# A change to a kernel

A Trainium2 kernel in raw Bass. Each change is traced through the code before it is run; then its result is given, and at the end why.

## The inputs

From the reference program:

~~~python
kernel_name = 'mk_vit_tower_d1_tok_img1024_r4_ce68cd'
~~~

The reference program's inputs, by name, type and shape:

~~~text
x: float32 [16, 256, 64, 2]
L0_tok_log_dt: float32 [256]
L0_tok_inv_A_real: float32 [256, 64]
L0_tok_A_imag: float32 [256, 64]
L0_tok_B_ri: float32 [256, 64, 2]
L0_attn_norm1_g: float32 [256]
L0_attn_norm1_b: float32 [256]
L0_attn_qkv_w: float32 [768, 256]
L0_attn_proj_w: float32 [256, 256]
L0_attn_proj_b: float32 [256]
L0_attn_norm2_g: float32 [256]
L0_attn_norm2_b: float32 [256]
L0_attn_fc1_w: float32 [1024, 256]
L0_attn_fc1_b: float32 [1024]
L0_attn_fc2_w: float32 [256, 1024]
L0_attn_fc2_b: float32 [256]
L0_ffn_Wq: float32 [256, 256]
L0_ffn_routers: float32 [255, 256]
L0_ffn_leaf_keys: float32 [256, 256]
L0_ffn_leaf_values: float32 [256, 256]
L0_ffn_Wout_w: float32 [256, 256]
L0_ffn_Wout_b: float32 [256]
~~~

## The kernel

This version passes the check below. Parts that the changes do not touch are left out, as marked.

~~~python
from contextlib import ExitStack
import concourse.bass as bass
from concourse import mybir
ALU = mybir.AluOpType
ACT = mybir.ActivationFunctionType
F32 = mybir.dt.float32
F32R = mybir.dt.float32r
P = 128
B, H, N, L = 16, 256, 64, 256
D = L
KD = D // P
HALVES = H // P
# ... lines 13 to 15 left out
NA = 8
ND = 4
SH = NA * NE
CH = 16
EX = NE - 1
CHUNKS = H // CH
PAIRS = CHUNKS // 2
LOGS = 8
HEADS, HD = 16, 16
HPB = P // HD
QW = P + HPB
HID = 1024
JH = HID // P
TT = 4
GT = TT * P
GROUPS = B * H // GT
LAST = GROUPS - 1
HT = 256
STEPS = 2 * GROUPS
FIRST = 12
SINGLE = 10
SPREAD = STEPS - 5
STATS = {5: (8,), 6: (9,), 7: (10, 11), 8: (12,), 9: (13,), 10: (14,), 11: (15,)}
LEVELS = 8
# ... lines 40 to 46 stand in the diff
POOL_TABLES = 1 + 2 * 6
CREDIT = 64
def vit_tower(nc, logdt, inv_ar, a_im, b_ri, c_ri, n1g, n1b, qkvT, projT, proj_b, n2g, n2b, fc1T, fc1_b,
              fc2T, fc2_b, wq, routersT, leafT, woutT, wout_b, consts, out):
    with ExitStack() as ctx:
        def size(shape):
            n = 4
            for s in shape[1:]:
                n *= s
            return -(-n // 32) * 32
        cursor = [-(-nc.sbuf_base // 32) * 32]
        def sb(name, shape, dt=F32):
            t = nc.alloc_sbuf_tensor_at(name, shape, dt, offset=cursor[0])
            cursor[0] += size(shape)
            return t
        def ps(name, shape):
            return ctx.enter_context(nc.psum_tensor(name, shape, F32))
        sems = []
        paces = ctx.enter_context(nc.semaphore("paces"))
        def sem(name):
            s = ctx.enter_context(nc.semaphore(name))
            return s
        def lsem(name):
            s = sem(name)
# ... lines 71 to 82 left out
        Er = sb("Er", [P, H, EX])
        Ei = sb("Ei", [P, H, EX])
        XY = sb("XY", [P, H, 2, NA])
        X, Y = XY[:, :, 0, :], XY[:, :, 1, :]
        U = sb("U", [P, 2, ND - 1, H])
# ... lines 88 to 92 left out
        ui = sb("ui", [P, ND - 1, H])
# ... lines 94 to 138 left out
        pwb = sb("pwb", [P, 3, 2, H])
        tE = sb("tE", [P, H, 3])
        pw = sb("pw", [P, 3, 2, H])
        phase1_end = max(phase1_end, cursor[0])
        cursor[0] = tables_at
        ldt = sb("ldt", [P, H])
        iar = sb("iar", [P, H])
        aim = sb("aim", [P, H])
        btab = sb("btab", [P, 2, H])
        base = sb("base", [P, 11, H])
# ... lines 149 to 182 left out
        PS = ps("PS", [P, 8, 512])
        def bank(b, w=512):
            return PS[:, b, 0:w]
        h0s = nc.dram_tensor("h0_scratch", [H, B, ND, SH], F32, kind="Internal").ap()
        qs = nc.dram_tensor("q_scratch", [KD, P, GROUPS, GT], F32, kind="Internal").ap()
        ld_exp, ld_aim, ld_b = sem("ld_exp"), sem("ld_aim"), sem("ld_b")
        ld_qkv, ld_const, ld_w2 = sem("ld_qkv"), sem("ld_const"), sem("ld_w2")
        act_tab, dve_set, pool_set, pe_set = sem("act_tab"), sem("dve_set"), sem("pool_set"), sem("pe_set")
# ... lines 191 to 227 left out
        def last_bank(s):
            return PS[:, (0, 1, 4, 5)[s % 4], 0:HT]
# ... lines 230 to 235 left out
        def last_out(h):
            return PS[:, 2 + h, :].rearrange("p (t d) -> p t d", t=2)
        def last_turned(h, k):
            return PS[:, 2, k * HT:(k + 1) * HT] if h == 0 else PS[:, (3, 2)[k], 0:HT]
        def last_rows(h, t):
            return PS[:, (0, 1, 4, 5)[2 * h + t], 0:D]
        def image(s, i):
            return 2 * (s % GROUPS) + i
        def kv_bank(i):
            return (1, 6)[i]
        def sums_bank(c):
            return 7 if c % 2 and c not in (5, 7) else 0
        def sums_before(c):
            return max([x for x in range(c) if sums_bank(x) == sums_bank(c)], default=-1)
        def power(j):
            if j < 3:
                return [pw[:, j, x, :] for x in range(2)]
            if j < 6:
                return [pwb[:, j - 3, x, :] for x in range(2)]
            return [U[:, 0, j - 6, :], ui[:, j - 6, :]]
        def apart(eng):
            eng.sem_inc(paces, 1)
        def three(pe, dst, ah, al, bh, bl, start, stop, **kw):
            pe.matmul(dst, ah, bh, start=start, stop=False, **kw)
            pe.matmul(dst, al, bh, start=False, stop=False, **kw)
            return pe.matmul(dst, ah, bl, start=False, stop=stop, **kw)
        @block.sync
# ... lines 263 to 270 stand in the diff
            sp.dma_start(const[:, :], consts).then_inc(ld_const, 16)
            for n, v in enumerate((n1g, n1b, n2g, n2b)):
                sp.dma_start(nrm[:, n, :], v).then_inc(ld_const, 16)
            sp.dma_start(fc1bias[:, :], fc1_b).then_inc(ld_const, 16)
            sp.dma_start(qkvraw[:, :, :], qkvT.rearrange("(k p) o -> p k o", p=P)).then_inc(ld_qkv, 16)
            for s in sems:
                sp.sem_inc(s, CREDIT)
            def load_c(it, par):
                n = 2 * it + par
                sp.wait_ge(c0done, CREDIT + n - 1)
                sp.wait_ge(wdone, CREDIT + 2 * n - 3)
                sp.dma_start(craw[:, par, 0, :, :], c_ri[:, :, bass.ds(n * CH, CH), :].rearrange(
                    "r n h c -> (r n) h c")).then_inc(cld[par], 16)
                sp.wait_ge(wdone, CREDIT + 2 * (n - 1))
                for r in range(2):
                    sp.dma_start(craw[r * N:(r + 1) * N, par, 1, :, :],
                                 c_ri[1 - r, :, bass.ds(n * CH, CH), :]).then_inc(crossld[par], 16)
            def load_h0(s):
                half, g = s // GROUPS, s % GROUPS
                sp.dma_start(h0[:, half, 2 * g:2 * g + 2, :],
                             h0s[half * P:(half + 1) * P, 2 * g:2 * g + 2].rearrange(
                                 "h c d a -> h c (d a)")).then_inc(h0ld[s], 16)
            def store_h0(n):
                sp.wait_ge(tokout, CREDIT + n + 1)
                sp.dma_start(h0s[n * CH:(n + 1) * CH].rearrange("(g f) c d a -> (f c d) g a", f=2),
                             tokev[:, n % 2, :, :]).then_inc(h0st[n % 2], 16)
            def store_q(s):
                sp.wait_ge(qdone, CREDIT + s + 1)
                x = slice(s // GROUPS * HT, (s // GROUPS + 1) * HT)
                sp.dma_start(qs[:, :, s % GROUPS, x].rearrange("k p x -> p k x"), qe[:, s % 2, :, :]).then_inc(qst[s % 2], 16)
            def load_weight(dst, src):
                sp.dma_start(dst, src.rearrange("(k p) o -> p k o", p=P)).then_inc(ld_w2, 16)
            for par in range(2):
                load_c(0, par)
            sp.wait_ge(pool_set, 1)
# ... lines 306 to 311 left out
            for par in range(2):
                sp.wait_ge(h0st[par], CREDIT + 16 * (PAIRS // 2))
# ... lines 314 to 325 left out
            for par in range(2):
                sp.wait_ge(h0st[par], CREDIT + 16 * PAIRS)
# ... lines 328 to 334 left out
            sp.wait_ge(dve_set, DVE_W1)
            sp.wait_ge(act_set, 4)
            for dst, src in ((pbias, proj_b), (fc2bias, fc2_b), (woutbias, wout_b)):
                sp.dma_start(dst[:, :], src.unsqueeze(0).to_broadcast([P, D])).then_inc(ld_bias, 16)
            def load_q(g):
                sp.wait_ge(attmm, CREDIT + g)
                for k in range(KD):
                    sp.dma_start(qf[:, k, :, :].rearrange("p t x -> p (t x)"),
                                 qs[k, :, bass.ds(g, 1), :].rearrange("p o x -> p (o x)")).then_inc(qfd, 16)
            def store_out(g):
                sp.wait_ge(outdone, CREDIT + 2 * (g + 1))
                for half in range(HALVES):
                    sp.dma_start(out[bass.ds(2 * g, 2), half * P:(half + 1) * P, :].rearrange("c p d -> p c d"),
                                 outb[:, 2 * half:2 * half + 2, :]).then_inc(outst, 16)
            for k in range(2):
                sp.wait_ge(qst[k], CREDIT + 16 * (GROUPS // 2 + 1))
# ... lines 351 to 357 left out
            for k in range(2):
                sp.wait_ge(qst[k], CREDIT + 16 * GROUPS)
            load_q(2)
            with sp.Fori(2, GROUPS - 1) as g:
# ... lines 362 to 365 left out
            for half in range(HALVES):
                sp.wait_ge(zout[half], CREDIT + 1)
                sp.dma_start(out[2 * LAST, half * P:(half + 1) * P, :], x2[:, 2 * half, :]).then_inc(outst, 16)
            sp.wait_ge(outst, CREDIT + 32 * LAST + 32)
            sp.wait_ge(lastst, 32)
        @block.gpsimd
        def _(pool):
            count = [0]
            def link(ins):
                count[0] += 1
                ins.then_inc(pool_set, 1)
                pool.wait_ge(pool_set, count[0])
            link(pool.memset(routraw[:, :, LEAVES - 1:LEAVES], 0.0))
            def rotated(outr, outi, ar, ai, br, bi, t):
                link(pool.tensor_tensor(outr, ar, br, ALU.mult))
                link(pool.tensor_tensor(t, ai, bi, ALU.mult))
                link(pool.tensor_tensor(outr, outr, t, ALU.subtract))
                link(pool.tensor_tensor(outi, ar, bi, ALU.mult))
                link(pool.tensor_tensor(t, ai, br, ALU.mult))
                link(pool.tensor_tensor(outi, outi, t, ALU.add))
            pool.wait_ge(dve_set, DVE_POWERS)
# ... lines 387 to 389 left out
            wr, wi = (pw[:, 2, x, :].unsqueeze(2).to_broadcast([P, H, 3]) for x in range(2))
            def shifted(half):
                hs = slice(half * P, (half + 1) * P)
                rotated(Er[:, hs, 4:7], Ei[:, hs, 4:7], Er[:, hs, 0:3], Ei[:, hs, 0:3], wr[:, hs, :], wi[:, hs, :],
# ... lines 394 to 396 left out
            def rotate(it, par):
                n = 2 * it + par
                pool.wait_ge(tokmm, CREDIT + n - 1)
                for x, w in enumerate((Wa, Wb)):
# ... lines 401 to 404 left out
                    c = craw[:, par, x, :, :].unsqueeze(1).to_broadcast([P, ND - 1, CH, B])
                    u = U[:, x, :, bass.ds(n * CH, CH)].unsqueeze(3).to_broadcast([P, ND - 1, CH, B])
                    apart(pool)
                    pool.tensor_tensor(w[:, par, :, :, 1:ND].rearrange("p h c d -> p d h c"), c, u,
                                       ALU.mult).then_inc(wdone, 1)
            def scales(s):
# ... lines 411 to 413 left out
                pool.tensor_scalar(pst[:, 0, :], v, EPS, None, ALU.add).then_inc(r1done, 1)
                pool.tensor_scalar(pst[:, 1, :], v, 1.0 + EPS, EPS * EPS, ALU.mult, ALU.add).then_inc(r1done, 1)
# ... lines 416 to 438 left out
            def rows(bias):
                return bias[:, :].unsqueeze(1).to_broadcast([P, TT, D])
            def add_proj_bias(g):
                pool.wait_ge(x1done, CREDIT + 4 * (g + 1))
                pool.tensor_tensor(x1[:, :, :], x1[:, :, :], rows(pbias), ALU.add).then_inc(x1b, 1)
            def rstd(g, stats, per, mv, pst, used, uses, done):
# ... lines 445 to 447 left out
                pool.tensor_scalar(pst[:, 0, :], mv[:, :, 1], EPS, None, ALU.add).then_inc(done, 1)
# ... lines 449 to 451 left out
                pool.tensor_tensor(pst[:, 3, :], pst[:, 2, :], pst[:, 1, :], ALU.mult).then_inc(done, 1)
            def residual(g):
# ... lines 454 to 459 left out
                pool.tensor_tensor(r_, h, x, ALU.add).then_inc(r2done, 1)
                pool.wait_ge(r2done, CREDIT + 2 * g + 1)
                apart(pool)
                pool.tensor_tensor(r, r, rows(fc2bias), ALU.add).then_inc(r2done, 1)
            def out_bias(g):
                pool.wait_ge(h1done, CREDIT + 11 * (g + 1))
                pool.wait_ge(outdone, CREDIT + 2 * g)
                pool.tensor_tensor(o1[:, :, :], h1[:, :, :], rows(woutbias), ALU.add).then_inc(o1done, 1)
# ... lines 468 to 477 left out
            turn(0, True, False)
            for k in range(2):
                pool.wait_ge(qst[k], CREDIT + 16 * GROUPS)
            turn(1, True, True)
            with pool.Fori(2, GROUPS) as it:
                turn(it, True, True)
            residual(LAST)
            def last_rstd(h):
                x = last_tiles(h)
                pool.wait_ge(zh1[h], CREDIT + 5)
                pool.wait_ge(x4done, CREDIT + 4 * LAST)
                pool.tensor_scalar(pst4[:, 0, x], mv4[:, x, 1], 4.0, 4.0 * EPS, ALU.mult, ALU.add).then_inc(zv4[h], 1)
                pool.wait_ge(zv4[h], CREDIT + 1)
                pool.tensor_tensor(pst4[:, 1, x], pst4[:, 0, x], halfpow[:, 0, x], ALU.pow).then_inc(zv4[h], 1)
            def last_out_bias(h):
                x = last_tiles(h)
                pool.wait_ge(zh1[h], CREDIT + 1)
                pool.wait_ge(outdone, CREDIT + 2 * LAST)
                pool.tensor_tensor(o1[:, x, :], h1[:, x, :], woutbias[:, :].unsqueeze(1).to_broadcast([P, 2, D]),
                                   ALU.add).then_inc(zo1[h], 1)
            last_rstd(0)
            last_rstd(1)
            last_out_bias(0)
# ... lines 501 to 506 stand in the diff
            act.wait_ge(ld_exp, 16 * 3)
            act.activation(base[:, 0, :], ldt[:, :], ACT.Exp).then_inc(act_tab, 1)
            act.activation(base[:, 1, :], iar[:, :], ACT.Exp).then_inc(act_tab, 1)
            act.wait_ge(dve_set, 9)
            act.activation(t0, zi, ACT.Square).then_inc(act_tab, 1)
            act.wait_ge(dve_set, 10)
            act.activation(den, omz, ACT.Square).then_inc(act_tab, 1)
            act.wait_ge(ld_b, 16 * 4)
            act.activation(X[:, :, 0], btab[:, 0, :], ACT.Copy, scale=sgn[:, 1:2]).then_inc(b_out, 1)
            act.activation(Y[:, :, 0], btab[:, 1, :], ACT.Copy, scale=-2.0).then_inc(b_out, 1)
            act.wait_ge(dve_set, DVE_Z)
            act.activation(PS[:, 0, 0:H], pw[:, 0, 0, :], ACT.Square).then_inc(act_tab, 1)
            act.activation(m, pw[:, 0, 1, :], ACT.Square).then_inc(act_tab, 1)
            act.wait_ge(dve_set, DVE_Z + 3)
            for j in range(1, LOGS - 1):
                act.wait_ge(act_tab, 6 + 2 * (j - 1))
                act.activation(base[:, 10 - j % 2, :], base[:, 9 + j % 2, :], ACT.Square).then_inc(act_tab, 1)
# ... lines 524 to 529 stand in the diff
                               ACT.Copy).then_inc(pw_out, 1)
            for e, j in ((0, 0), (1, 1), (3, 2)):
                for x, t in enumerate((Er, Ei)):
# ... lines 533 to 539 stand in the diff
            act.activation(qkvh[:, :, :], qkvraw[:, :, :], ACT.Copy).then_inc(act_set, 1)
            def operands(n):
                act.wait_ge(cld[n % 2], CREDIT + 16 * (n // 2 + 1))
                act.wait_ge(tokmm, CREDIT + n - 1)
                act.activation(Wa[:, n % 2, :, :, 0], craw[:, n % 2, 0, :, :], ACT.Copy).then_inc(c0done, 1)
                act.activation(M[:, n % 2, :, :, 0], X[:, n * CH:(n + 1) * CH, :], ACT.Copy).then_inc(m0done, 1)
            def tables(n):
                act.wait_ge(vdone, CREDIT + 3 * n - 4 + (3 if n > SINGLE else 0))
                act.activation(bank(7, D), XY[:, n * CH:(n + 1) * CH, :, :].rearrange("p h x a -> p (h x a)"),
                               ACT.Copy).then_inc(xyld, 1)
            def token_row(n):
                act.wait_ge(h0st[n % 2], CREDIT + 16 * (n // 2))
                act.wait_ge(tokmm, CREDIT + n + 1)
                b = 0 if n >= SINGLE else n % 2
                act.activation(tokev[:, n % 2, :, :].rearrange("p g a -> p (g a)"), bank(b), ACT.Copy).then_inc(
                    tokout, 1)
            def paired_operands(it, par):
                n = 2 * it + par
                act.wait_ge(cld[par], CREDIT + 16 * (it + 1))
                act.wait_ge(tokmm, CREDIT + n - 1)
                act.activation(Wa[:, par, :, :, 0], craw[:, par, 0, :, :], ACT.Copy).then_inc(c0done, 1)
            def paired_tables(it, par):
                n = 2 * it + par
                act.wait_ge(vdone, CREDIT + 3 * n - 4)
                act.activation(bank(7 - par, D),
                               XY[:, bass.ds(n * CH, CH), :, :].rearrange("p h x a -> p (h x a)"),
                               ACT.Copy).then_inc(xyld, 1)
            def m_unshifted(it, par):
# ... lines 568 to 570 left out
                act.activation(M[:, par, :, :, 0], X[:, bass.ds(n * CH, CH), :], ACT.Copy).then_inc(m0done, 1)
            def token_out(it, par):
# ... lines 573 to 575 left out
                act.activation(tokev[:, par, :, :].rearrange("p g a -> p (g a)"), bank(par), ACT.Copy).then_inc(
# ... lines 577 to 582 left out
            def y_high(s):
                act.wait_ge(yT, CREDIT + s + 1)
                act.wait_ge(kvmm, CREDIT + 2 * (s - 1))
                for k in range(KD):
                    y = PS[:, 4, k * HT:(k + 1) * HT]
                    act.activation(y, y, ACT.Identity, bias=nrm[:, 1, k:k + 1], scale=nrm[:, 0, k:k + 1]).then_inc(
                        yaff, 1)
                act.wait_ge(yaff, CREDIT + KD * (s + 1))
                act.activation(yh[:, s % 2, :, :].rearrange("p k x -> p (k x)"), bank(4), ACT.Copy).then_inc(yhd, 1)
# ... lines 592 to 597 left out
            def kv_parts(s, i):
# ... lines 599 to 602 left out
                act.activation(ke[:, i, :], PS[:, b, 0:D], ACT.Exp).then_inc(kvact, 1)
                act.activation(kr[:, i, :], PS[:, b, 0:D], ACT.Relu).then_inc(kvact, 1)
# ... lines 605 to 609 left out
                act.activation(v, PS[:, b, D:2 * D].rearrange("p (k c) -> p k c", k=KD), ACT.Copy).then_inc(kvact, 1)
            act.wait_ge(dve_set, DVE_U)
# ... lines 612 to 627 left out
            act.activation(b1add[:, :], PS[:, 0, 0:JH], ACT.Copy).then_inc(b1copied, 1)
            act.activation(routraw[:, :, :].rearrange("p k x -> p (k x)"), bank(4), ACT.Copy).then_inc(staged, 1)
            act.activation(leafraw[:, :, :].rearrange("p k x -> p (k x)"), bank(5), ACT.Copy).then_inc(staged, 1)
# ... lines 631 to 661 left out
            act.activation(projh[:, :, :], projraw[:, :, :], ACT.Copy).then_inc(act_set, 1)
            act.wait_ge(staged, 2)
            act.activation(gateh[:, :, :], routraw[:, :, :], ACT.Copy).then_inc(act_set, 1)
            step(CHUNKS - FIRST + 1)
            act.activation(leafh[:, :, :], leafraw[:, :, :], ACT.Copy, scale=2.0 ** -LEVELS).then_inc(act_set, 1)
            for s in range(CHUNKS - FIRST + 2, SPREAD):
                step(s)
            def high(dst, b, made, g, used, uses, done):
                act.wait_ge(made, CREDIT + g + 1)
                act.wait_ge(used, CREDIT + uses)
                for k in range(KD):
                    act.activation(dst(k), bank(b + k), ACT.Copy).then_inc(done, 1)
            def gelu(g, j):
# ... lines 675 to 679 left out
                act.activation(gh[:, j % 2, :], bank(j % 2), ACT.Copy).then_inc(gact, 1)
            def remake_x1(g):
                act.wait_ge(x2done, CREDIT + 11 * g)
                for t in range(TT):
                    m, r = (mr[:, x, t // 2, bass.ds(2 * g + t % 2, 1)] for x in range(2))
                    h = h0[:, t // 2, bass.ds(2 * g + t % 2, 1), :].rearrange("p o d -> p (o d)")
                    act.activation(x1[:, t, :], h, ACT.Identity, bias=m, scale=r).then_inc(x1done, 1)
            def normalize(dst, x, pst, g, scale, used, uses, done):
                act.wait_ge(scale, CREDIT + 3 * (g + 1))
                act.wait_ge(used, CREDIT + uses)
                for t in range(TT):
                    act.activation(dst[:, t, :], x[:, t, :], ACT.Identity, bias=pst[:, 3, t:t + 1],
                                   scale=pst[:, 1, t:t + 1]).then_inc(done, 1)
            def turn(it, a, m, f):
# ... lines 694 to 710 left out
                if f:
                    act.wait_ge(gtmm, CREDIT + it - 1)
                    act.wait_ge(tree, CREDIT + 16 * (it - 2))
                    for b in range(2):
                        act.activation(th[:, 2 * b:2 * b + 2, :], bank(6 + b), ACT.Tanh, scale=0.5).then_inc(
# ... lines 716 to 727 left out
            act.wait_ge(dve_set, DVE_W1)
# ... lines 729 to 732 left out
            act.activation(fc1h[:, 0, :], fc1raw[:, 0, :], ACT.Copy, scale=nrm[:, 2, 0:1]).then_inc(act_set, 1)
            step(SPREAD + 2)
            act.activation(fc1h[:, 1, :], fc1raw[:, 1, :], ACT.Copy, scale=nrm[:, 2, 1:2]).then_inc(act_set, 1)
            act.activation(fc2h[:, :, :], fc2raw[:, :, :], ACT.Copy).then_inc(act_set, 1)
# ... lines 737 to 747 left out
            def last_gelu(s):
# ... lines 749 to 756 left out
                act.activation(last_slot(gh, s), last_bank(s), ACT.Copy).then_inc(lga, 1)
            def normalize_tiles(first):
                act.wait_ge(v4done, CREDIT + 3 * LAST)
                act.wait_ge(x4T, CREDIT + LAST - 1)
                for t in (first, first + 1):
                    act.activation(x4[:, t, :], h1[:, t, :], ACT.Identity, bias=pst4[:, 3, t:t + 1],
                                   scale=pst4[:, 1, t:t + 1]).then_inc(x4done, 1)
            def tanh():
                act.wait_ge(gtmm, CREDIT + LAST)
                act.wait_ge(tree, CREDIT + 16 * (LAST - 1))
                for b in range(2):
                    act.activation(th[:, 2 * b:2 * b + 2, :], bank(6 + b), ACT.Tanh, scale=0.5).then_inc(thdone, 1)
            def last_centered(h):
                act.wait_ge(zh1[h], CREDIT + 6)
                act.wait_ge(x4T, CREDIT + LAST)
                for t in (2 * h, 2 * h + 1):
                    act.activation(x4[:, t, :], h1[:, t, :], ACT.Identity, bias=pst4[:, 2, t:t + 1],
                                   scale=1.0).then_inc(zx4[h], 1)
            def last_x4_high(h):
                act.wait_ge(gtmm, CREDIT + LAST)
                if h == 0:
                    act.wait_ge(zxT[h], CREDIT + 1)
                    act.activation(last_x(x4Th, h), last_out(h), ACT.Copy).then_inc(zxh[h], 1)
                else:
                    for k in range(KD):
                        act.wait_ge(zxT[h], CREDIT + k + 1)
                        act.activation(x4Th[:, k, HT:2 * HT], last_turned(h, k), ACT.Copy).then_inc(zxh[h], 1)
            def last_tanh(h):
                act.wait_ge(zv4[h], CREDIT + 2)
                act.wait_ge(tree, CREDIT + 16 * LAST)
                for t in range(2):
                    act.wait_ge(zgt[h], CREDIT + t + 1)
                    act.activation(th[:, 2 * h + t, :], last_rows(h, t), ACT.Tanh,
                                   scale=pst4[:, 1, 2 * h + t:2 * h + t + 1]).then_inc(zth[h], 1)
            def last_leaf_high(h):
                act.wait_ge(lvmm, CREDIT + LAST)
                if h == 0:
                    act.wait_ge(zlT[h], CREDIT + 1)
                    act.activation(last_x(lTh, h), last_out(h), ACT.Copy).then_inc(zlh[h], 1)
                else:
                    for k in range(KD):
                        act.wait_ge(zlT[h], CREDIT + k + 1)
                        act.activation(lTh[:, k, HT:2 * HT], last_turned(h, k), ACT.Copy).then_inc(zlh[h], 1)
# ... lines 800 to 833 left out
        def _(dve):
            count = [0]
            def link(ins):
                count[0] += 1
                ins.then_inc(dve_set, 1)
                dve.wait_ge(dve_set, count[0])
            def tt(out_, a, b, op):
                link(dve.tensor_tensor(out_, a, b, op))
            link(dve.memset(sgn[0:N, 0:1], -1.0))
            link(dve.memset(sgn[N:P, 0:1], 1.0))
            link(dve.memset(sgn[0:N, 1:2], 2.0))
            link(dve.memset(sgn[N:P, 1:2], -2.0))
            link(dve.memset(ones[:, :], 1.0))
            link(dve.memset(halfpow[:, :, :], -0.5))
            link(dve.memset(Wb[:, :, :, :, 0], 0.0))
            dve.wait_ge(act_tab, 2)
            dt, ea = base[:, 0, :], base[:, 1, :]
            zr, zi, omz, t0, den, t1, nr = (base[:, k, :] for k in range(2, 9))
            link(dve.scalar_tensor_tensor(zr, ea, -0.5, dt, ALU.mult, ALU.mult))
            dve.wait_ge(ld_aim, 16 * 2)
            link(dve.scalar_tensor_tensor(zi, aim[:, :], 0.5, dt, ALU.mult, ALU.mult))
            link(dve.tensor_scalar(omz, zr, -1.0, 1.0, ALU.mult, ALU.add))
            link(dve.scalar_tensor_tensor(nr, zr, 1.0, omz, ALU.add, ALU.mult))
            dve.wait_ge(act_tab, 4)
            tt(den, den, t0, ALU.add)
            tt(nr, nr, t0, ALU.subtract)
            link(dve.reciprocal(t1, den))
            tt(pw[:, 0, 0, :], nr, t1, ALU.mult)
            link(dve.scalar_tensor_tensor(pw[:, 0, 1, :], zi, 2.0, t1, ALU.mult, ALU.mult))
            assert count[0] == DVE_Z, count[0]
            link(dve.scalar_tensor_tensor(pw[:, 1, 1, :], pw[:, 0, 0, :], 2.0, pw[:, 0, 1, :], ALU.mult, ALU.mult))
            dve.wait_ge(act_tab, 6)
            tt(pw[:, 1, 0, :], PS[:, 0, 0:H], base[:, 9, :], ALU.subtract)
            tt(base[:, 10, :], PS[:, 0, 0:H], base[:, 9, :], ALU.add)
            for j in range(1, LOGS - 1):
                (wr, wi), (dr, di) = power(j), power(j + 1)
                link(dve.scalar_tensor_tensor(di, wr, 2.0, wi, ALU.mult, ALU.mult))
# ... lines 871 to 895 stand in the diff
                dve.wait_ge(vdone, CREDIT + 3 * n)
                xy = PS[:, b, 0:D].rearrange("p (h x a) -> p h x a", h=CH, x=2)
                Ma = PS[:, 2:4, :].rearrange("p b x -> p (b x)")[:, 0:CH * NA * EX].rearrange(
                    "p (h a e) -> p h a e", h=CH, a=NA)
                for r, (e, to) in enumerate(((Er, Ma), (Ei, Mb[:, :, :, :]))):
                    x = xy[:, :, r, :].unsqueeze(3).to_broadcast([P, CH, NA, EX])
                    w = e[:, bass.ds(n * CH, CH), :].unsqueeze(2).to_broadcast([P, CH, NA, EX])
                    dve.tensor_tensor(to, x, w, ALU.mult).then_inc(vdone, 1)
            def product_sums(n, par):
                dve.wait_ge(tokmm, CREDIT + n - 1)
                dve.wait_ge(vdone, CREDIT + 3 * n + 2)
                Ma = PS[:, 2:4, :].rearrange("p b x -> p (b x)")[:, 0:CH * NA * EX].rearrange(
                    "p (h a e) -> p h a e", h=CH, a=NA)
                dve.tensor_tensor(M[:, par, :, :, 1:NE], Ma, Mb[:, :, :, :], ALU.add).then_inc(vdone, 1)
            dve.wait_ge(pool_set, POOL_TABLES)
            with dve.Fori(0, PAIRS // 2) as it:
                for par in range(2):
                    products(2 * it + par, 7 - par)
                    product_sums(2 * it + par, par)
            dve.wait_ge(pool_set, POOL_TABLES + 6)
            for n in range(CHUNKS // 2, SINGLE):
                products(n, 7 - n % 2)
                product_sums(n, n % 2)
            def tile(s, i):
# ... lines 920 to 927 left out
            def norm1_apply(s):
# ... lines 929 to 931 left out
                for i in range(2):
                    dve.tensor_scalar(xh[:, s % 2 * 2 + i, :], tile(s, i), mv1[:, s, i, 0:1],
                                      pst1[:, s, 3, i:i + 1], ALU.subtract, ALU.mult).then_inc(xh1, 1)
                m, r = (mr[:, x, s // GROUPS, image(s, 0):image(s, 0) + 2] for x in range(2))
                r1 = pst1[:, s, 2, :]
                dve.scalar_tensor_tensor(m, mv1[:, s, :, 0], -1.0, r1, ALU.mult, ALU.mult).then_inc(xh1, 1)
                dve.tensor_copy(r, r1).then_inc(xh1, 1)
            def y_low(s):
                dve.wait_ge(kvmm, CREDIT + 2 * (s - 1))
                dve.wait_ge(yhd, CREDIT + s + 1)
                dve.tensor_tensor(yl[:, s % 2, :, :].rearrange("p k x -> p (k x)"), bank(4),
                                  yh[:, s % 2, :, :].rearrange("p k x -> p (k x)").bitcast(F32),
                                  ALU.subtract).then_inc(yld, 1)
            def q_elu(s):
                dve.wait_ge(qact, CREDIT + 2 * (s + 1))
                q = qe[:, s % 2, :, :]
                dve.scalar_tensor_tensor(q, q, 1.0, qr[:, :, :], ALU.min, ALU.add).then_inc(qdone, 1)
            def k_elu(s, i):
# ... lines 950 to 957 left out
                dve.scalar_tensor_tensor(k, e, 1.0, r, ALU.min, ALU.add).then_inc(kdone, 1)
            def kv_mask(c):
                dve.wait_ge(ksmm, CREDIT + c + 1)
                new = PS[:, sums_bank(c), 0:KD * (P + 1)].rearrange("p (k x) -> p k x", k=KD)
                m = kvm[:, c, :, :]
                dve.tensor_tensor(m[:, :, 0:P], new[:, :, 0:P], mask.unsqueeze(1).to_broadcast([P, KD, P]),
                                  ALU.mult).then_inc(kvdone, 1)
                dve.tensor_tensor(m[:, :, P:QW], new[:, :, P:P + 1].to_broadcast([P, KD, HPB]),
                                  mask8.unsqueeze(1).to_broadcast([P, KD, HPB]), ALU.mult).then_inc(kvdone, 1)
# ... lines 967 to 969 left out
            one = ones[:, 0:1].unsqueeze(1)
            link(dve.tensor_copy(vt[:, :, :, P], one.to_broadcast([P, 2, KD])))
            link(dve.tensor_copy(vt0[:, :, :, P], one.to_broadcast([P, B, KD])))
            dve.wait_ge(act_set, 1)
            tt(qkvl[:, :, :], qkvraw[:, :, :], qkvh[:, :, :].bitcast(F32), ALU.subtract)
            dve.wait_ge(ld_const, 16 * 6)
            dve.wait_ge(b1copied, 1)
            tt(fc1bias[:, :], fc1bias[:, :], b1add[:, :], ALU.add)
# ... lines 978 to 1016 left out
            tt(projl[:, :, :], projraw[:, :, :], projh[:, :, :].bitcast(F32), ALU.subtract)
            step(CHUNKS - FIRST + 1)
            dve.wait_ge(act_set, 4)
            tt(gatel[:, :, :], routraw[:, :, :], gateh[:, :, :].bitcast(F32), ALU.subtract)
            link(dve.scalar_tensor_tensor(leafl[:, :, :], leafraw[:, :, :], 2.0 ** -LEVELS,
                                          leafh[:, :, :].bitcast(F32), ALU.mult, ALU.subtract))
# ... lines 1023 to 1025 left out
            def attention(g, banks=(4, 5, 6)):
# ... lines 1027 to 1029 left out
                for b in range(3):
                    n = min(3, TT * KD - 3 * b)
                    r = PS[:, banks[b], 0:n * QW].rearrange("p (r x) -> p r x", x=QW)
                    dve.tensor_scalar(zden[:, 3 * b:3 * b + n, :], r[:, :, P:QW], EPS_ATTN, None,
                                      ALU.add).then_inc(attdone, 1)
# ... lines 1035 to 1039 left out
                for b in range(3):
                    n = min(3, TT * KD - 3 * b)
                    r = PS[:, banks[b], 0:n * QW].rearrange("p (r x) -> p r x", x=QW)
                    dve.tensor_tensor(regions[:, 3 * b:3 * b + n, :].rearrange("p r (h e) -> p r h e", h=HPB),
                                      r[:, :, 0:P].rearrange("p r (h e) -> p r h e", h=HPB),
                                      zrec[:, 3 * b:3 * b + n, :].unsqueeze(3).to_broadcast([P, n, HPB, HD]),
                                      ALU.mult).then_inc(attdone, 1)
            def low(dst, high, b, used, uses, hdone, g, done, ks=range(KD)):
                dve.wait_ge(used, CREDIT + uses)
                for k in ks:
                    dve.wait_ge(hdone, CREDIT + KD * g + k + 1)
                    dve.tensor_tensor(dst(k), bank(b + k), high(k).bitcast(F32), ALU.subtract).then_inc(done, 1)
            def stats(x, bst, mv, pst, done, k):
# ... lines 1053 to 1061 left out
                dve.tensor_scalar(pst[:, 2, :], mv[:, :, 0], -1.0, None, ALU.mult).then_inc(done, 1)
            def residual2(g, bank0=4):
# ... lines 1064 to 1067 left out
                for b in range(2):
                    dve.tensor_tensor(x2[:, 2 * b:2 * b + 2, :], PS[:, bank0 + b, :].rearrange("p (t d) -> p t d", t=2),
                                      x1[:, 2 * b:2 * b + 2, :], ALU.add).then_inc(x2done, 1)
                stats(x2, bst2, mv2, pst2, x2done, CREDIT + 11 * g + 2)
            def gelu_low(g, j):
# ... lines 1073 to 1075 left out
                dve.tensor_tensor(gl[:, j % 2, :], bank(j % 2), gh[:, j % 2, :].bitcast(F32),
                                  ALU.subtract).then_inc(gldone, 1)
            def leaf_probabilities(g, first, last):
                k = CREDIT + 16 * g
                if first == 0:
# ... lines 1081 to 1083 left out
                    dve.tensor_scalar(lpA[:, :, 1:2], th[:, :, 0:1], 1.0, None, ALU.add).then_inc(tree, 1)
                    dve.tensor_scalar(lpA[:, :, 0:1], th[:, :, 0:1], -1.0, 1.0, ALU.mult, ALU.add).then_inc(
                        tree, 1)
                for level in range(max(first, 1), last):
# ... lines 1088 to 1092 left out
                    dve.scalar_tensor_tensor(pairs[:, :, :, 1], th[:, :, n - 1:2 * n - 1], 1.0, nodes,
                                             ALU.add, ALU.mult).then_inc(tree, 1)
                    dve.wait_ge(tree, k + 2 * level + 1)
                    dve.scalar_tensor_tensor(pairs[:, :, :, 0], nodes, 2.0, pairs[:, :, :, 1],
                                             ALU.mult, ALU.subtract).then_inc(tree, 1)
            def finish(g):
# ... lines 1099 to 1101 left out
                for b in range(2):
                    dve.tensor_tensor(outb[:, 2 * b:2 * b + 2, :],
                                      PS[:, 6 + b, :].rearrange("p (t d) -> p t d", t=2),
                                      o1[:, 2 * b:2 * b + 2, :], ALU.add).then_inc(outdone, 1)
            def after_mlp(g, more):
# ... lines 1107 to 1111 left out
                for b in range(2):
                    dve.tensor_tensor(h1[:, 2 * b:2 * b + 2, :], PS[:, 2 + b, :].rearrange("p (t d) -> p t d", t=2),
                                      r[:, 2 * b:2 * b + 2, :], ALU.add).then_inc(h1done, 1)
# ... lines 1115 to 1161 left out
            link(dve.scalar_tensor_tensor(fc1l[:, 0, :], fc1raw[:, 0, :], nrm[:, 2, 0:1], fc1h[:, 0, :].bitcast(F32),
                                          ALU.mult, ALU.subtract))
# ... lines 1164 to 1166 left out
            link(dve.scalar_tensor_tensor(fc1l[:, 1, :], fc1raw[:, 1, :], nrm[:, 2, 1:2], fc1h[:, 1, :].bitcast(F32),
                                          ALU.mult, ALU.subtract))
            step(SPREAD + 3)
            for j in range(2):
                w = slice(j * JH // 2, (j + 1) * JH // 2)
                tt(fc2l[:, w, :], fc2raw[:, w, :], fc2h[:, w, :].bitcast(F32), ALU.subtract)
# ... lines 1173 to 1186 left out
            def last_gelu_low(s):
# ... lines 1188 to 1192 left out
                dve.tensor_tensor(last_slot(gl, s), last_bank(s), last_slot(gh, s).bitcast(F32),
                                  ALU.subtract).then_inc(lgl, 1)
            def last_h1(h):
# ... lines 1196 to 1200 left out
                dve.tensor_tensor(h1[:, x, :], last_out(h), r2[:, LAST % 2, x, :], ALU.add).then_inc(zh1[h], 1)
# ... lines 1202 to 1208 left out
                if h == 0:
                    dve.tensor_scalar(pst4[:, 2, x], mv4[:, x, 0], -1.0, None, ALU.mult).then_inc(zh1[h], 1)
                else:
                    dve.wait_ge(x4T, CREDIT + LAST)
                    for t in (2 * h, 2 * h + 1):
                        dve.tensor_scalar(x4[:, t, :], h1[:, t, :], mv4[:, t, 0:1], None,
                                          ALU.subtract).then_inc(zx4[h], 1)
            def last_x4_low(h):
                dve.wait_ge(gtmm, CREDIT + LAST)
                if h == 0:
                    dve.wait_ge(zxh[h], CREDIT + 1)
                    dve.tensor_tensor(last_x(x4Tl, h), last_out(h), last_x(x4Th, h).bitcast(F32),
                                      ALU.subtract).then_inc(zxl[h], 1)
                else:
                    for k in range(KD):
                        dve.wait_ge(zxh[h], CREDIT + k + 1)
                        dve.tensor_tensor(x4Tl[:, k, HT:2 * HT], last_turned(h, k), x4Th[:, k, HT:2 * HT].bitcast(F32),
                                          ALU.subtract).then_inc(zxl[h], 1)
            def last_tree(h, first, last):
                x = last_tiles(h)
                done = ztr[h]
                if first == 0:
                    dve.wait_ge(zth[h], CREDIT + 2)
                    dve.wait_ge(lT, CREDIT + LAST)
                    dve.tensor_scalar(lpA[:, x, 1:2], th[:, x, 0:1], 1.0, None, ALU.add).then_inc(done, 1)
                    dve.tensor_scalar(lpA[:, x, 0:1], th[:, x, 0:1], -1.0, 1.0, ALU.mult, ALU.add).then_inc(done, 1)
                for level in range(max(first, 1), last):
# ... lines 1236 to 1240 left out
                    dve.scalar_tensor_tensor(pairs[:, :, :, 1], th[:, x, n - 1:2 * n - 1], 1.0, nodes,
                                             ALU.add, ALU.mult).then_inc(done, 1)
                    dve.wait_ge(done, CREDIT + 2 * level + 1)
                    dve.scalar_tensor_tensor(pairs[:, :, :, 0], nodes, 2.0, pairs[:, :, :, 1],
                                             ALU.mult, ALU.subtract).then_inc(done, 1)
            def last_leaf_low(h):
                dve.wait_ge(lvmm, CREDIT + LAST)
                if h == 0:
                    dve.wait_ge(zlh[h], CREDIT + 1)
                    dve.tensor_tensor(last_x(lTl, h), last_out(h), last_x(lTh, h).bitcast(F32),
                                      ALU.subtract).then_inc(zll[h], 1)
                else:
                    for k in range(KD):
                        dve.wait_ge(zlh[h], CREDIT + k + 1)
                        dve.tensor_tensor(lTl[:, k, HT:2 * HT], last_turned(h, k), lTh[:, k, HT:2 * HT].bitcast(F32),
                                          ALU.subtract).then_inc(zll[h], 1)
            def last_finish(h):
                dve.wait_ge(zo1[h], CREDIT + 1)
                for t in range(2):
                    dve.wait_ge(zlv[h], CREDIT + t + 1)
                    dve.tensor_tensor(x2[:, 2 * h + t, :], last_rows(h, t), o1[:, 2 * h + t, :],
                                      ALU.add).then_inc(zout[h], 1)
# ... lines 1263 to 1293 left out
        def _(pe):
            def tokens(n, par, b):
# ... lines 1296 to 1299 left out
                for i in range(CH):
                    rows = slice(64 * (i % 2), 64 * (i % 2) + 64)
                    dst = PS[rows, b, (i // 2) * SH:(i // 2 + 1) * SH]
# ... lines 1303 to 1306 left out
            def transposes(src, b, done):
                for k in range(KD):
                    for t in range(TT):
                        mm = pe.transpose(PS[:, b + k, t * P:(t + 1) * P], src[:, t, k * P:(k + 1) * P], ident)
                mm.then_inc(done, 1)
            def y_transposes(s):
                pe.wait_ge(xh1, CREDIT + 4 * s + 2)
                pe.wait_ge(yld, CREDIT + s)
                for k in range(KD):
                    for i in range(2):
                        mm = pe.transpose(PS[:, 4, k * HT + i * P:k * HT + (i + 1) * P],
                                          xh[:, s % 2 * 2 + i, k * P:(k + 1) * P], ident)
                mm.then_inc(yT, 1)
            def q_products(s):
# ... lines 1321 to 1323 left out
                for o in range(KD):
                    w = slice(o * P, (o + 1) * P)
                    for k in range(KD):
                        mm = three(pe, PS[:, 5, o * HT:(o + 1) * HT], qkvh[:, k, w], qkvl[:, k, w], yh[:, s % 2, k, :],
                                   yl[:, s % 2, k, :], k == 0, k == KD - 1)
                mm.then_inc(qmm, 1)
            def kv_products(s, i):
                x = slice(i * P, (i + 1) * P)
                pe.wait_ge(kvact, CREDIT + 3 * (2 * s + i - 1))
                for k in range(KD):
                    mm = three(pe, bank(kv_bank(i)), yh[:, s % 2, k, x], yl[:, s % 2, k, x], qkvh[:, k, D:3 * D],
                               qkvl[:, k, D:3 * D], k == 0, k == KD - 1)
                mm.then_inc(kvmm, 1)
            def kv_sums(c):
                i = c % 2
                pe.wait_ge(kdone, CREDIT + B + c + 1)
                pe.wait_ge(kvact, CREDIT + 3 * (B + c + 1))
                pe.wait_ge(kvdone, CREDIT + 2 * (sums_before(c) + 1))
                for half in range(HALVES):
                    for k in range(KD):
                        key = (kvm[:, c, k, 0:P], kt[:, i, k * P:(k + 1) * P])[half]
                        value = (vt0[:, c, k, :], vt[:, i, k, :])[half]
                        mm = pe.matmul(PS[:, sums_bank(c), k * (P + 1):(k + 1) * (P + 1)], key, value,
                                       start=half == 0 and k == 0, stop=half == 1, skip_group_check=True)
                mm.then_inc(ksmm, 1)
            pe.wait_ge(ld_w2, 16 * 7)
            pe.wait_ge(pool_set, 1)
            pe.wait_ge(ld_const, 16 * 6)
            pe.wait_ge(dve_set, DVE_POWERS)
            for o in range(KD):
                for k in range(KD):
                    mm = pe.matmul(PS[:, 4, o * LEAVES:(o + 1) * LEAVES], wqraw[:, k, o * P:(o + 1) * P],
                                   routraw[:, k, :], start=k == 0, stop=k == KD - 1)
            mm.then_inc(pe_set, 1)
            for o in range(KD):
                for k in range(KD):
                    mm = pe.matmul(PS[:, 5, o * D:(o + 1) * D], leafraw[:, k, o * P:(o + 1) * P], woutraw[:, k, :],
                                   start=k == 0, stop=k == KD - 1)
            mm.then_inc(pe_set, 1)
            for j in range(JH):
                for k in range(KD):
                    mm = pe.matmul(PS[:, 0, j:j + 1], fc1raw[:, k, j * P:(j + 1) * P], nrm[:, 3, k:k + 1],
                                   start=k == 0, stop=k == KD - 1)
            mm.then_inc(pe_set, 1)
            pe.wait_ge(b1copied, 1)
            with pe.Fori(0, SINGLE // 2) as it:
                for par in range(2):
                    pe.wait_ge(tokout, CREDIT + 2 * it + par - 1)
                    tokens(2 * it + par, par, par)
            pe.wait_ge(staged, 2)
            for n in range(SINGLE, CHUNKS):
                s = n - FIRST
                if s == 0:
                    pe.wait_ge(dve_set, DVE_ALL)
                if s + 1 >= 0:
                    y_transposes(s + 1)
# ... lines 1380 to 1400 left out
            def attention(g, banks=(4, 5, 6)):
# ... lines 1402 to 1404 left out
                for t in range(TT):
                    for k in range(KD):
                        r = t * KD + k
                        kv = kvm[:, bass.ds(2 * g + t % 2, 1), k, :].rearrange("p o x -> p (o x)")
                        mm = pe.matmul(PS[:, banks[r // 3], (r % 3) * QW:(r % 3 + 1) * QW], qf[:, k, t, :], kv,
                                       start=True, stop=True)
                mm.then_inc(attmm, 1)
            def rows_out(b, ah, al, wh, wl, done, tiles=range(TT)):
                for t in tiles:
                    x = slice(t * P, (t + 1) * P)
                    for k in range(KD):
                        mm = three(pe, PS[:, b + t // 2, (t % 2) * D:(t % 2 + 1) * D], ah[:, k, x], al[:, k, x],
# ... lines 1417 to 1431 left out
            def fc2(g, j):
# ... lines 1433 to 1437 left out
                for t in range(TT):
                    x = slice(t * P, (t + 1) * P)
                    mm = three(pe, PS[:, 2 + t // 2, (t % 2) * D:(t % 2 + 1) * D], gh[:, j % 2, x],
# ... lines 1441 to 1504 left out
            pe.wait_ge(dve_set, DVE_W1)
# ... lines 1506 to 1521 left out
            pe.wait_ge(dve_set, DVE_W2)
# ... lines 1523 to 1624 left out
def kernel(**inputs):
# ... lines 1626 to 1634 left out
    laid = [
        ("logdt", a["L0_tok_log_dt"]),
        ("inv_ar", a["L0_tok_inv_A_real"].T),
# ... lines 1638 to 1664 left out
    out = nc.dram_tensor("out_tokens", (B, H, D), F32, kind="ExternalOutput").ap()
# ... lines 1666 to 1668 left out
~~~

## The check

Each version is built for the chip and then run in the instruction-level simulator with its race detector on. The run must end, and the outputs must be finite and agree with the reference within bounds. A version can fail by a data race, a semaphore race, a deadlock, NaN or inf, wrong values, a read of memory that it has not written, or a refusal by the build. The simulator fills memory that was never written with NaN and refuses most reads of bytes that still belong to an earlier tile.

## Change 1, to the kernel above

~~~diff
--- before.py
+++ after.py
@@ -40,7 +40,7 @@
 LEAVES = 256
 DVE_Z = 7 + 9
 DVE_POWERS = DVE_Z + 3 + 2 * (LOGS - 2)
-DVE_U = DVE_POWERS + 6 * 4
+DVE_U = DVE_POWERS + 4 + 4 + 4 + 5
 DVE_ALL = DVE_U + 4
 DVE_W1 = DVE_ALL + 3
 DVE_W2 = DVE_W1 + 2 + KD
@@ -263,8 +263,7 @@
         def _(sp):
             halves = [slice(r * N, (r + 1) * N) for r in range(2)]
             sp.dma_start(ldt[:, :], logdt.unsqueeze(0).to_broadcast([P, H])).then_inc(ld_exp, 16)
-            for rows in halves:
-                sp.dma_start(iar[rows, :], inv_ar).then_inc(ld_exp, 16)
+            sp.dma_start(iar[halves[0], :], inv_ar).then_inc(ld_exp, 16)
             for r, rows in enumerate(halves):
                 sp.dma_start(btab[rows, 0, :], b_ri[r]).then_inc(ld_b, 16)
                 sp.dma_start(btab[rows, 1, :], b_ri[1 - r]).then_inc(ld_b, 16)
@@ -501,6 +500,7 @@
             last_out_bias(1)
         @block.scalar
         def _(act):
+            act.dma_start(iar[N:P, :], inv_ar).then_inc(ld_exp, 16)
             for r in range(2):
                 act.dma_start(aim[r * N:(r + 1) * N, :], a_im).then_inc(ld_aim, 16)
             zi, omz, t0, den, m = (base[:, k, :] for k in (3, 4, 5, 6, 9))
@@ -524,6 +524,7 @@
                 if j > 1:
                     act.wait_ge(dve_set, DVE_Z + 3 + 2 * (j - 1))
                 act.activation(PS[:, 0, 0:H], power(j)[0], ACT.Square).then_inc(act_tab, 1)
+            act.activation(base[:, 9, :], base[:, 10, :], ACT.Copy, scale=3.0).then_inc(act_tab, 1)
             act.wait_ge(dve_set, DVE_POWERS)
             for j in range(3):
                 act.activation(bank((6, 7, 1)[j]), pwb[:, j, :, :].rearrange("p x h -> p (x h)"),
@@ -533,7 +534,7 @@
                     act.activation(t[:, :, e], pw[:, j, x, :], ACT.Copy).then_inc(e_out, 1)
             for d in range(ND - 1):
                 if d == 2:
-                    act.wait_ge(dve_set, DVE_POWERS + 6)
+                    act.wait_ge(dve_set, DVE_POWERS + 4)
                 act.activation(U[:, 1, d, :], ui[:, d, :], ACT.Copy, scale=sgn[:, 0:1]).then_inc(u_out, 1)
             act.wait_ge(ld_qkv, 16)
             act.wait_ge(ld_const, 16 * 6)
@@ -871,25 +872,34 @@
                 dve.wait_ge(act_tab, 6 + 2 * j)
                 link(dve.scalar_tensor_tensor(dr, PS[:, 0, 0:H], 2.0, base[:, 10 - j % 2, :], ALU.mult, ALU.subtract))
             assert count[0] == DVE_POWERS, count[0]
-            t = PS[:, 2, 0:H]
-            for to, op, first, second in ((U[:, 0, 2, :], ALU.subtract, 0, 1), (ui[:, 2, :], ALU.add, 1, 0)):
-                (ar, ai), (br, bi) = power(6), power(7)
-                tt(t, ai, (br, bi)[second], ALU.mult)
-                tt(to, ar, (br, bi)[first], ALU.mult)
-                tt(to, to, t, op)
+            ur, ui1, ur2 = U[:, 0, 0, :], ui[:, 0, :], PS[:, 0, 0:H]
+            link(dve.scalar_tensor_tensor(PS[:, 3, 0:H], ur2, 4.0, base[:, 10, :], ALU.mult, ALU.subtract))
+            dve.wait_ge(act_tab, 7 + 2 * (LOGS - 2))
+            link(dve.scalar_tensor_tensor(PS[:, 2, 0:H], ur2, 4.0, base[:, 9, :], ALU.mult, ALU.subtract))
+            tt(ui[:, 2, :], PS[:, 3, 0:H], ui1, ALU.mult)
+            tt(U[:, 0, 2, :], PS[:, 2, 0:H], ur, ALU.mult)
             dve.wait_ge(b_out, 2)
             for j, m in ((0, 1), (1, 2), (2, 4)):
                 dve.wait_ge(pw_out, j + 1)
-                wr, wi = (PS[:, (6, 7, 1)[j], x * H:(x + 1) * H].unsqueeze(2).to_broadcast([P, H, m])
-                          for x in range(2))
-                t = PS[:, 2:4, :].rearrange("p b x -> p (b x)")[:, 0:H * m].rearrange("p (h m) -> p h m", m=m)
+                wr, wi = (PS[:, (6, 7, 1)[j], x * H:(x + 1) * H] for x in range(2))
+                wr = wr.unsqueeze(2).unsqueeze(3).to_broadcast([P, H, 2, m])
+                wi = wi.unsqueeze(2).to_broadcast([P, H, m])
+                t = PS[:, 2:4, :].rearrange("p b x -> p (b x)")
                 x, y, x_, y_ = X[:, :, 0:m], Y[:, :, 0:m], X[:, :, m:2 * m], Y[:, :, m:2 * m]
-                tt(t, y, wi, ALU.mult)
-                tt(x_, x, wr, ALU.mult)
-                tt(x_, x_, t, ALU.add)
-                tt(t, x, wi, ALU.mult)
-                tt(y_, y, wr, ALU.mult)
-                tt(y_, y_, t, ALU.subtract)
+                xy, xy_ = XY[:, :, :, 0:m], XY[:, :, :, m:2 * m]
+                if m < 4:
+                    t = t[:, 0:2 * H * m].rearrange("p (h x m) -> p h x m", x=2, m=m)
+                    tt(t, xy, wr, ALU.mult)
+                    tt(x_, y, wi, ALU.mult)
+                    link(dve.scalar_tensor_tensor(y_, x, -1.0, wi, ALU.mult, ALU.mult))
+                    tt(xy_, xy_, t, ALU.add)
+                else:
+                    t = t.rearrange("p (h m) -> p h m", m=m)
+                    tt(xy_, xy, wr, ALU.mult)
+                    tt(t, y, wi, ALU.mult)
+                    tt(x_, x_, t, ALU.add)
+                    tt(t, x, wi, ALU.mult)
+                    tt(y_, y_, t, ALU.subtract)
             assert count[0] == DVE_U, count[0]
             def products(n, b):
                 dve.wait_ge(xyld, CREDIT + n + 1)
~~~

### Trace

1. The hunks in order.
- `DVE_U` becomes `DVE_POWERS + 4 + 4 + 4 + 5`, that is +17 where it was +24.
- The sync queue now loads only the first half of `iar`.
- The scalar queue loads `iar[N:P, :]`, incrementing `ld_exp`.
- Scalar gains a Copy from `base[:, 10, :]` to `base[:, 9, :]` with scale 3.0, incrementing `act_tab`.
- Scalar's wait before `U[:, 1, 2, :]` drops from `DVE_POWERS + 6` to `+ 4`.
- Vector's third power is rebuilt from bank 0, banks 2 and 3, `base` 9 and 10, `ui` and `U`. The doubling of `X` and `Y` is regrouped over `XY`.

2. `DVE_U`: are there 17 links? The power block has two `scalar_tensor_tensor` and two `tt`, giving 4. For m=1 and m=2 there are four links each, giving 8. For m=4 there are five. The sum 4+8+5 = 17 satisfies `assert count[0] == DVE_U`. `DVE_ALL`, `DVE_W1` and `DVE_W2` are defined from it and move together.

3. `iar` loads: do the halves and the count still add up? `ldt` gives 16, `iar[0:64]` 16 and `iar[64:128]` 16. `act.wait_ge(ld_exp, 16 * 3)` needs all 48, so no partial count is used. The scalar queue may start a DMA. Both halves are complete before `base[:, 1, :]` is computed.

4. Algebra of the third power. `LOGS` is 8, so the loops run j = 1..6. Before them `base` 10 holds |w|². At j=1 scalar writes `base` 9 = |w²|², at j=2 `base` 10 = |w⁴|², and at j=6 `base` 10 = |w⁶⁴|². Bank 0 then holds ur², since `power(6)` is `U[:, 0, 0, :]` and `ui[:, 0, :]`. The imaginary part of u³ is ui(3ur² − ui²) = ui(4ur² − |u|²), and the real part is ur(ur² − 3ui²) = ur(4ur² − 3|u|²). The code computes these in bank 3 and bank 2, so the values are right if the operands are intact.

5. `act_tab` count: 2 exponentials, 2 squares, 2 more, then 12 in the loop makes 18. The added Copy makes 19. Vector waits for `7 + 2 * (LOGS - 2)` = 19, which matches and covers its read of `base` 9.

6. Is the added Copy's source complete? Scalar writes `base` 10 at j=6 as increment 17, then bank 0 as increment 18, then reads `base` 10. The last wait on its own semaphore was `6 + 2 * 5` = 16. The wait between them is `DVE_Z + 3 + 10`, met by vector's j=5 real part, which itself waited only for `act_tab` 16. Nothing printed waits for 17. Elsewhere scalar waits on its own increment before such a read, as with `yaff` and `staged`; in this loop j=2 waits for 8 before reading what increment 7 wrote. The Trainium skill's VectorE page measured stale reads for unguarded same-engine read-after-write, though an intervening vector op removed them. It does not settle this scalar case, so this is a probable ordering fault and not the strongest one. The overwrite of `base` 9 is ordered against vector's j=5 read by that `DVE_Z + 13` wait.

7. Who else uses bank 0 after `DVE_POWERS`? Previously vector's last read of `PS[:, 0, 0:H]` was the j=6 `dr`, which is the increment reaching `DVE_POWERS`. Now `ur2 = PS[:, 0, 0:H]` is read by the links numbered `DVE_POWERS + 1` and `DVE_POWERS + 2`; the second also waits for `act_tab` 19. The tensor engine has `pe.wait_ge(dve_set, DVE_POWERS)`, then matmuls into bank 4, then bank 5, then `pe.matmul(PS[:, 0, j:j + 1], fc1raw..., nrm[:, 3, k:k + 1], ...)` for j = 0..7.

8. Is anything else holding those matmuls back? Their printed waits are `ld_w2` 112, `pool_set` 1, `ld_const` 96 and `dve_set` at `DVE_POWERS`. None requires `DVE_POWERS + 2`. The work on banks 4 and 5 takes time but gives no ordering. Columns 0..7 of bank 0 lie inside 0..255, so the bytes overlap: the tensor engine may overwrite ur² for h = 0..7 while vector still has to read it. The lines that issue the `ld_w2` loads are left out. A hidden wait there could delay the group, but the explicit `DVE_POWERS` wait is the guard printed, and it is now two links too early. The skill's PSUM page further says a TensorE write and a VectorE read in one bank and quadrant collide even at different addresses.

9. Other banks. Scalar's copies after `DVE_POWERS` go to 6, 7 and 1. The new block uses 0, 2 and 3, so no clash arises with scalar. The tensor products `tokens` write banks 0 and 1 much later, after `b1copied`.

10. The lowered wait: `ui[:, 2, :]` is link +3 and `U[:, 0, 2, :]` is link +4. Scalar's wait for +4 covers its read of `ui[:, 2, :]`. Pool's lines that first use `U` are partly left out; nothing is assumed of them.

11. Doubling. For m=1, `t` takes 2·256·1 = 512 floats; for m=2, 1024, exactly banks 2 and 3. Then x_ = y·wi and y_ = −x·wi, and adding `t` gives x·wr + y·wi and y·wr − x·wi, the old formulas. For m=4 the product by `wr` goes straight to `xy_`, and `t` of 256·4 = 1024 floats carries each cross term. Each instruction has at most one PSUM tensor input: `tt(t, xy, wr)` reads one, `tt(xy_, xy_, t)` reads one. `PS[:, 3, 0:H]` and `PS[:, 2, 0:H]` are each used with an SBUF operand. Every `link` waits, so reuse of `t` is ordered. The `pw_out` waits cover banks 6, 7 and 1.

12. Weighing. Counts, algebra and operand rules hold. At least two orderings do not: vector's new reads of bank 0 against the tensor engine's `fc1` bias products, released at `DVE_POWERS`, and scalar's unguarded read of `base` 10. The scalar one comes earlier in the program, and the bank 0 one is firmer as a cross-engine race. Both are of the same kind. The forecast is a data race reported by the detector.

Verdict before the run: it fails with a data race (chance of passing: 9 in 100).

### Result

The version failed with a data race.

~~~text
RaceCondition: Single-core race (core 0)
READ(base_110) without proper synchronization with prior op WRITE(base_110) which is Activation instruction #22, but this READ is only synchronized with Activation instructions through #21.
Prior Instruction I-941 : ACT Activation wait:S[act_tab]>=16 out=[dt.float32@base_110_set+2560:[[2816, 128], [1, 256]]] in=[dt.float32@base_110_set+2304:[[2816, 128], [1, 256]], 0, 1, 0] func=ActivationFunctionType.Square  update:S[act_tab]++1
Current Instruction I-944 : ACT Activation out=[dt.float32@base_110_set+2304:[[2816, 128], [1, 256]]] in=[dt.float32@base_110_set+2560:[[2816, 128], [1, 256]], 0, 3, 0] func=ActivationFunctionType.Copy  update:S[act_tab]++1
~~~

## Trying a fix

Step 6 found this fault: I-944, the Copy with scale 3, reads `base` 10, written by I-941 as activation #22, with scalar synchronized only through #21. Scalar needs `act_tab` 18. The bank 0 race of steps 7 and 8 needs TensorE held until `DVE_POWERS + 2`.

~~~diff
--- before.py
+++ after.py
@@ -525,4 +525,5 @@
                     act.wait_ge(dve_set, DVE_Z + 3 + 2 * (j - 1))
                 act.activation(PS[:, 0, 0:H], power(j)[0], ACT.Square).then_inc(act_tab, 1)
+            act.wait_ge(act_tab, 6 + 2 * (LOGS - 2))
             act.activation(base[:, 9, :], base[:, 10, :], ACT.Copy, scale=3.0).then_inc(act_tab, 1)
             act.wait_ge(dve_set, DVE_POWERS)
@@ -1360,5 +1361,5 @@
             pe.wait_ge(pool_set, 1)
             pe.wait_ge(ld_const, 16 * 6)
-            pe.wait_ge(dve_set, DVE_POWERS)
+            pe.wait_ge(dve_set, DVE_POWERS + 2)
             for o in range(KD):
                 for k in range(KD):
~~~

Waiting for 18 completes the writes of `base` 10 and bank 0 and the earlier read of `base` 9 before the Copy. Vector's second link completes both bank 0 reads before TensorE starts. Neither wait depends on TensorE, so no cycle arises, and no count changes. The remaining risk is a left-out load or write that reuses `base` once `DVE_POWERS` is reached, since vector now reads `base` 9 and 10 after it. Chance of passing: 77 in 100.

The patched version passed the check.

The run confirms that the patched version, not run on a chip, passes. It proves neither hunk alone, and the TensorE race was never reported. The patch cures both orderings but adds more order than needed. "Scalar needs `act_tab` 18" is false: 17 covers I-941, and the Copy does not need the bank 0 Square, which is increment 18. The TensorE wait also holds the bank 4 and 5 products; it could stand before the `fc1raw` loop.

## Why change 1 failed

Queue order does not count as completion between two Activation instructions: the message and the code's own waits on `act_tab` both show it. Before the change no scalar instruction read `base` 10 after the loop. Inside it, `act.wait_ge(act_tab, 6 + 2 * (j - 1))` stood ahead of each such read.

Harm on a chip is unclear: one Square stands between the pair, while the stale operand that the skill's VectorE page reports for ScalarE is an accumulator output used as the very next instruction's `scale`.

The trace in hindsight. The forecast of a data race was right, but the trace's weighing leaned on another pair. Step 6 found the reported race with the right numbers (16, 17, 18).

Overbroad: step 6, "Nothing printed waits for 17". Vector's j = 6 wait is 6 + 2·6 = 18 and covers 17, but scalar meets no result of it before the Copy. Step 6, "not the strongest one", and step 12, "the bank 0 one is firmer", are a ranking without support: the message names the scalar pair and says nothing of bank 0.

Steps 7 and 8's second fault is supported by the code: bank 0 is read by links +1 and +2, while the tensor engine waited for `DVE_POWERS`. The patched version waits for `DVE_POWERS + 2`, so lacks it. No run shows that race. Step 8 leaves open a hidden wait behind the `ld_w2` loads, which rests on left-out lines.

To carry over. When an added instruction reads what an earlier instruction on its own engine wrote, compute the increment number of that write and check that a wait ahead of the read reaches it, directly or through another engine's increment that itself waited for it, or that an explicit drain of that engine stands between the two. When reads of a PSUM bank are added after a milestone such as `DVE_POWERS`, recheck the other engine's wait on that milestone.
